# A change to a kernel

A Trainium2 kernel in Tile for eight cores. Each change is traced through the code before it is run; then its result is given, and at the end why.

## The inputs

From the reference program:

~~~python
kernel_name = 'mk_conv_seq_d1_conv_nchw512_7d1596'
_drawn_inputs = setup_float32
def setup_float32(seed: int = 0):
    np.random.seed(seed)
    _w = jnp.asarray
    def _rec_inputs():
        import jax
        import jax.numpy as jnp
        _gk = jax.random.key(0)
        x = 7.22e-05 + 1 * jax.random.normal(jax.random.fold_in(_gk, 1), (16, 512, 32, 32), jnp.float32)
        return x
    x = _rec_inputs()
    def _L0_conv_setup():
        import jax, jax.numpy as jnp
        import numpy as np
        B, C, H, W = (16, 512, 32, 32)
        GROUPS = 32
        EPS = 1e-05
        def _group_norm(x, w, b):
            Bs, Cs, Hs, Ws = x.shape
            xg = x.reshape(Bs, GROUPS, Cs // GROUPS, Hs, Ws)
            mean = xg.mean(axis=(2, 3, 4), keepdims=True)
            var = xg.var(axis=(2, 3, 4), keepdims=True)
            xn = (xg - mean) * jax.lax.rsqrt(var + EPS)
            xn = xn.reshape(Bs, Cs, Hs, Ws)
            return xn * w[None, :, None, None] + b[None, :, None, None]
        key = jax.random.key(0)
        ks = jax.random.split(key, 7)
        s = 1.0 / np.sqrt(C)
        return {'x': jax.random.normal(ks[0], (B, C, H, W), dtype=jnp.float32), 'gn_w': jnp.ones((C,), dtype=jnp.float32), 'gn_b': jnp.zeros((C,), dtype=jnp.float32), 'qkv_w': jax.random.normal(ks[1], (3 * C, C), dtype=jnp.float32) * s, 'qkv_b': jnp.zeros((3 * C,), dtype=jnp.float32), 'proj_w': jax.random.normal(ks[2], (C, C), dtype=jnp.float32) * s, 'proj_b': jnp.zeros((C,), dtype=jnp.float32)}
    _L0_conv_all = _L0_conv_setup()
    _L0_conv_in = {k: v for k, v in _L0_conv_all.items() if k in ('gn_w', 'gn_b', 'qkv_w', 'qkv_b', 'proj_w', 'proj_b', )}
    del _L0_conv_all
    return {
        "x": x,
        "L0_conv_gn_w": _L0_conv_in["gn_w"],
        "L0_conv_gn_b": _L0_conv_in["gn_b"],
        "L0_conv_qkv_w": _L0_conv_in["qkv_w"],
        "L0_conv_qkv_b": _L0_conv_in["qkv_b"],
        "L0_conv_proj_w": _L0_conv_in["proj_w"],
        "L0_conv_proj_b": _L0_conv_in["proj_b"],
    }
def setup_float32(seed=0):
    import zlib
    import numpy as np
    out = dict(_drawn_inputs(seed))
    spreads = {'L0_conv_gn_w': (1.0, 0.6),
     'L0_conv_gn_b': (0.0, 0.1),
     'L0_conv_qkv_b': (0.0, 0.1),
     'L0_conv_proj_b': (0.0, 0.1)}
    factors = {}
    for name, (base, spread) in spreads.items():
        noise = np.random.default_rng([zlib.crc32(name.encode()), seed]).standard_normal(out[name].shape)
        drawn = base * np.exp(spread * noise) if base else spread * noise
        out[name] = jnp.asarray(drawn.astype(out[name].dtype))
    for name, factor in factors.items():
        out[name] = (out[name] * factor).astype(out[name].dtype)
    return out
def setup_inputs():
    return {k: jnp.asarray(v).astype(jnp.bfloat16) for k, v in setup_float32(0).items()}
~~~

## The kernel

This version passes the check below.

~~~python
import numpy as np
import concourse.bass as bass
from concourse import mybir
from concourse.libnrt import PhysicalAddress, get_dma_mask_from_physical, logical_to_physical_core_id
BF = mybir.dt.bfloat16
F32 = mybir.dt.float32
ALU = mybir.AluOpType
ACTF = mybir.ActivationFunctionType
AX = mybir.AxisListType
ET = mybir.EngineType
EPS = 1e-5
SCALE = 1.0 / float(np.sqrt(512.0))
RANKS = ("core_a", "core_b", "hbm")
UNITS = [(0, 0, 4), (0, 4, 4), (1, 0, 4), (1, 4, 2), (1, 6, 2)]
def input_shard_spec():
    return {
        "x": (RANKS, None, None, None),
        "L0_conv_proj_w": (RANKS, None),
        "L0_conv_proj_b": (RANKS,),
    }
def _phys(arm, rank):
    base = arm.logical % 128 - arm.logical % 8
    return logical_to_physical_core_id(base + rank, arm.node_id_4, trn_type="TRN2")
def _mask(arm, src, dst):
    return get_dma_mask_from_physical(_phys(arm, src), _phys(arm, dst))
def kernel(tc, ins, outs):
    nc = tc.nc
    out = outs[0]
    ov = out[:, :, :, :].rearrange("(s b) (t p) h w -> p s b t (h w)", b=2, p=128)
    xv = ins["x"][:, :, :, :].rearrange("b (t p) h w -> p b t (h w)", p=128)
    wqkv = ins["L0_conv_qkv_w"][:, :].rearrange("(s t p) c -> p s t c", s=3, p=128)
    ident_d = nc.inline_tensor(np.eye(128, dtype=np.float32), name="ident_tab")
    g_d = nc.inline_tensor(np.kron(np.eye(8, dtype=np.float32), np.full((16, 16), 1.0 / 16, np.float32)), name="grp_tab")
    from contextlib import ExitStack
    with ExitStack() as es:
        pool = es.enter_context(tc.sbuf_pool(name="sbuf", bufs=1))
        wk = es.enter_context(tc.sbuf_pool(name="work", bufs=2))
        ps = es.enter_context(tc.psum_pool(name="ps", bufs=2))
        dram = es.enter_context(tc.tile_pool(name="dram", bufs=1, space=bass.MemoryType.DRAM))
        land0 = dram.tile([7, 2, 4, 128, 512], BF, name="land0")
        land1 = pool.tile([128, 4, 7, 1024], BF, name="land1")
        wpv = pool.tile([128, 8, 5, 64], BF, name="wpv")
        def big(name):
            return ps.tile([128, 2, 512], F32, name=name, tag="big")
        def half(name, tag):
            return ps.tile([128, 512], F32, name=name, tag=tag)
        cc = es.enter_context(tc.collective(replica_groups=[list(range(8))], shared_outs=[land0[:], land1[:], wpv[:]], sems=21))
        es.enter_context(tc.manual_schedule(engines={ET.PE, ET.DVE, ET.Activation}))
        xt = [[pool.tile([128, 1024], BF, name=f"x{b}_{t}") for t in range(4)] for b in range(2)]
        ident = pool.tile([128, 128], F32, name="ident")
        identb = pool.tile([128, 128], BF, name="identb")
        gmat = pool.tile([128, 128], F32, name="gmat")
        prm = pool.tile([20, 128], BF, name="prm")
        prmf = pool.tile([128, 20], F32, name="prmf")
        prmb = pool.tile([128, 20], BF, name="prmb")
        wqs = pool.tile([128, 4, 512], BF, name="wqs")
        wks = pool.tile([128, 4, 512], BF, name="wks")
        wvs = pool.tile([128, 4, 512], BF, name="wvs")
        wps = pool.tile([64, 512], BF, name="wps")
        bps = pool.tile([1, 64], BF, name="bps")
        ones = pool.tile([128, 512], BF, name="ones")
        nhalf = pool.tile([128, 4], F32, name="nhalf")
        st = [pool.tile([128, 3, 4], F32, name=f"st{b}") for b in range(2)]
        nc.vector.memset(ones[:], 1.0)
        nc.gpsimd.memset(nhalf[:], -0.5)
        for b in range(2):
            nc.gpsimd.memset(st[b][:], 0.0)
        nc.scalar.dma_start(out=ident[:], in_=ident_d[:, :])
        nc.scalar.dma_start(out=prm[0:4, :], in_=ins["L0_conv_gn_w"][:].rearrange("(t p) -> t p", p=128))
        nc.scalar.dma_start(out=prm[4:8, :], in_=ins["L0_conv_gn_b"][:].rearrange("(t p) -> t p", p=128))
        nc.scalar.dma_start(out=prm[8:20, :], in_=ins["L0_conv_qkv_b"][:].rearrange("(t p) -> t p", p=128))
        for t in range(4):
            nc.sync.dma_start(out=xt[0][t][:], in_=xv[:, 0, t])
        nc.scalar.dma_start(out=wqs[:, 0:2], in_=wqkv[:, 0, 0:2])
        nc.scalar.dma_start(out=wks[:, 0:2], in_=wqkv[:, 1, 0:2])
        nc.sync.dma_start(out=gmat[:], in_=g_d[:, :])
        nc.sync.dma_start(out=wqs[:, 2:4], in_=wqkv[:, 0, 2:4])
        nc.sync.dma_start(out=wks[:, 2:4], in_=wqkv[:, 1, 2:4])
        nc.sync.dma_start(out=wps[:], in_=ins["L0_conv_proj_w"][:, :])
        nc.sync.dma_start(out=wvs[:], in_=wqkv[:, 2])
        nc.sync.dma_start(out=bps[:], in_=ins["L0_conv_proj_b"][:].rearrange("(o c) -> o c", o=1))
        for t in range(4):
            nc.sync.dma_start(out=xt[1][t][:], in_=xv[:, 1, t])
        warm = half("warm", "t")
        for i in range(10):
            nc.tensor.matmul(warm[:], lhsT=ones[:, 0:128], rhs=ones[:], start=True, stop=True)
        def stats_dve(b, t):
            bs = wk.tile([128, 2, 6], F32, name="bs")
            for i in range(2):
                nc.vector.bn_stats(out=bs[:, i, :], in_=xt[b][t][:, bass.ts(i, 512)])
            nc.vector.bn_aggr(out=st[b][:, 0:2, t], in_=bs[:])
        def stats_act(b, t):
            for row, func, scale in ((0, ACTF.Copy, 1.0 / 1024), (1, ACTF.Square, 1.0 / 32)):
                junk = wk.tile([128, 1024], BF, name="junk")
                nc.scalar.activation(out=junk[:], in_=xt[b][t][:], func=func, scale=scale, accum_out=st[b][:, row, t:t + 1])
        def affine(b, n_dve):
            nc.vector.tensor_tensor(out=st[b][:, 2, 0:n_dve], in0=st[b][:, 0, 0:n_dve], in1=st[b][:, 0, 0:n_dve], op=ALU.mult)
            pg = half("pg", "t")
            nc.tensor.matmul(pg[:, 0:8], lhsT=gmat[:], rhs=st[b][:, 0:2, :].rearrange("p s t -> p (s t)"), start=True, stop=False)
            nc.tensor.matmul(pg[:, 4:8], lhsT=gmat[:], rhs=st[b][:, 2, :], start=False, stop=True)
            gs = wk.tile([128, 2, 4], F32, name="gs")
            nc.vector.tensor_copy(out=gs[:].rearrange("p s t -> p (s t)"), in_=pg[:, 0:8])
            m2 = wk.tile([128, 4], F32, name="m2")
            nc.vector.tensor_tensor(out=m2[:], in0=gs[:, 0], in1=gs[:, 0], op=ALU.mult)
            ve = wk.tile([128, 4], F32, name="ve")
            nc.vector.scalar_tensor_tensor(out=ve[:], in0=gs[:, 1], scalar=EPS, in1=m2[:], op0=ALU.add, op1=ALU.subtract)
            rs = wk.tile([128, 4], F32, name="rs")
            nc.gpsimd.tensor_tensor(out=rs[:], in0=ve[:], in1=nhalf[:], op=ALU.pow)
            ga = wk.tile([128, 4], F32, name="ga")
            nc.vector.tensor_tensor(out=ga[:], in0=rs[:], in1=prmf[:, 0:4], op=ALU.mult)
            gm = wk.tile([128, 4], F32, name="gm")
            nc.vector.tensor_tensor(out=gm[:], in0=ga[:], in1=gs[:, 0], op=ALU.mult)
            gb = wk.tile([128, 4], F32, name="gb")
            nc.vector.tensor_tensor(out=gb[:], in0=prmf[:, 4:8], in1=gm[:], op=ALU.subtract)
            return ga, gb
        hs = [[pool.tile([128, 1024], BF, name=f"h{b}_{t}") for t in range(4)] for b in range(2)]
        def norm(b, t, gab):
            nc.vector.tensor_scalar(out=hs[b][t][:], in0=xt[b][t][:], scalar1=gab[0][:, t:t + 1], scalar2=gab[1][:, t:t + 1], op0=ALU.mult, op1=ALU.add)
        for t in range(3):
            stats_dve(0, t)
        stats_act(0, 3)
        nc.gpsimd.tensor_copy(out=identb[:], in_=ident[:])
        pt = ps.tile([128, 1024], BF, name="pt", tag="o")
        nc.tensor.transpose(pt[:, 0:20], prm[:], identb[0:20, 0:20])
        nc.vector.tensor_copy(out=prmf[:], in_=pt[:, 0:20])
        nc.vector.tensor_copy(out=prmb[:], in_=pt[:, 0:20])
        amat = [pool.tile([128, 512], BF, name=f"a{j}") for j in range(4)]
        pa = [big("pa"), big("pa")]
        def a_part(ks):
            for k in ks:
                for j in range(4):
                    nc.tensor.matmul(pa[j // 2][:, j % 2], lhsT=wqs[:, k, bass.ts(j, 128)], rhs=wks[:, k], start=(k == 0), stop=(k == 3))
        a_part((0, 1))
        gab0 = affine(0, 3)
        a_part((2, 3))
        for j in range(4):
            nc.scalar.copy(out=amat[j][:], in_=pa[j // 2][:, j % 2])
        for t in range(4):
            norm(0, t, gab0)
        tb = pool.tile([128, 4], F32, name="tb")
        pq = half("pq", "o")
        for j in range(4):
            for k in range(4):
                nc.tensor.matmul(pq[:, j:j + 1], lhsT=wks[:, k, bass.ts(j, 128)], rhs=prmb[:, 8 + k:9 + k], start=(k == 0), stop=(k == 3))
        nc.vector.tensor_scalar(out=tb[:], in0=pq[:, 0:4], scalar1=SCALE, scalar2=None, op0=ALU.mult)
        def wpv_slice():
            pw = ps.tile([128, 1024], BF, name="pw", tag="o")
            for k in range(4):
                nc.tensor.transpose(pw[:, bass.ts(k, 64)], wps[:, bass.ts(k, 128)], identb[0:64, 0:64])
            wpt = pool.tile([128, 4, 64], BF, name="wpt")
            nc.vector.tensor_copy(out=wpt[:].rearrange("p k c -> p (k c)"), in_=pw[:, 0:256])
            bvb = pool.tile([128, 4, 128], BF, name="bvb")
            for k in range(4):
                nc.gpsimd.tensor_scalar(out=bvb[:, k, :], in0=ones[:, 0:128], scalar1=prmf[:, 16 + k:17 + k], scalar2=None, op0=ALU.mult)
            pv = half("pv", "o")
            for j in range(4):
                for k in range(4):
                    nc.tensor.matmul(pv[:, bass.ts(j, 64)], lhsT=wvs[:, k, bass.ts(j, 128)], rhs=wpt[:, k, :], start=(k == 0), stop=(k == 3))
            for k in range(4):
                nc.tensor.matmul(pv[:, 256:320], lhsT=bvb[:, k, :], rhs=wpt[:, k, :], start=(k == 0), stop=False)
            nc.tensor.matmul(pv[:, 256:320], lhsT=ones[0:1, 0:128], rhs=bps[:], start=False, stop=True)
            mine = pool.tile([128, 5, 64], BF, name="wpv_mine")
            nc.vector.tensor_copy(out=mine[:].rearrange("p k c -> p (k c)"), in_=pv[:, 0:320])
            inc = cc.remote_dma_broadcast_einops(wpv[:], mine[:], remote_sem=cc.sems[20], repeat="R p j c -> S p R j c")
            cc.wait_inc(cc.sems[20], inc, acquire=[wpv[:]])
        tt = {}
        def t_proj(b, j):
            tt[b, j] = pool.tile([128, 1024], BF, name=f"t{b}_{j}", tag=f"t{j}")
            pp = big("pp")
            for k in range(4):
                for i in range(2):
                    nc.tensor.matmul(pp[:, i], lhsT=amat[k][:, bass.ts(j, 128)], rhs=hs[b][k][:, bass.ts(i, 512)], start=(k == 0), stop=(k == 3))
            nc.scalar.activation(out=tt[b, j][:], in_=pp[:].rearrange("p i n -> p (i n)"), func=ACTF.Identity, bias=tb[:, j:j + 1], scale=SCALE)
        prob = {}
        diag = {}
        pT = {}
        def unit_of(i):
            for u, (b, n0, nt) in enumerate(UNITS):
                if b == i // 8 and n0 <= i % 8 < n0 + nt:
                    return u, i % 8 - n0
        def scores(i):
            b, n = i // 8, i % 8
            pp = big("pp")
            for k in range(4):
                for c in range(2):
                    nc.tensor.matmul(pp[:, c], lhsT=tt[b, k][:, bass.ts(n, 128)], rhs=hs[b][k][:, bass.ts(c, 512)], start=(k == 0), stop=(k == 3))
            flat = pp[:].rearrange("p i n -> p (i n)")
            nm = wk.tile([128, 1], F32, name="nm", bufs=4)
            nc.vector.reduce_max(out=nm[:], in_=flat, axis=AX.X, negate=True)
            prob[i] = wk.tile([128, 1024], BF, name="prob", bufs=4)
            rsum = wk.tile([128, 1], F32, name="rsum", bufs=4)
            nc.scalar.activation(out=prob[i][:], in_=flat, func=ACTF.Exp, bias=nm[:], accum_out=rsum[:])
            diag[i] = (rsum, wk.tile([128, 128], BF, name="diag", bufs=4))
        def weights(i):
            rsum, d = diag[i]
            ri = wk.tile([128, 1], F32, name="ri", bufs=4)
            nc.vector.reciprocal(out=ri[:], in_=rsum[:])
            nc.vector.tensor_scalar(out=d[:], in0=ident[:], scalar1=ri[:], scalar2=None, op0=ALU.mult)
        def flip(i):
            u, n = unit_of(i)
            if n == 0:
                pT[u] = pool.tile([128, 8, 512], BF, name=f"pT{u}", tag="pT", bufs=2)
            for g in range(2):
                pp = half("pf", "t")
                for m in range(4):
                    nc.tensor.matmul(pp[:, bass.ts(m, 128)], lhsT=prob[i][:, bass.ts(g * 4 + m, 128)], rhs=diag[i][1][:], start=True, stop=True)
                dst = pT[u][:, g * 4:g * 4 + 4, bass.ts(n, 128)]
                src = pp[:].rearrange("p (m n) -> p m n", m=4)
                if g == 0:
                    nc.scalar.copy(out=dst, in_=src)
                else:
                    nc.vector.tensor_copy(out=dst, in_=src)
        vs = {}
        def values(b, m):
            vs[b, m] = pool.tile([128, 512], BF, name=f"v{b}_{m}", tag=f"v{m}")
            pp = half("pv", "o")
            for k in range(4):
                nc.tensor.matmul(pp[:], lhsT=hs[b][k][:, bass.ts(m, 128)], rhs=wpv[:, :, k, :], start=(k == 0), stop=(k == 3))
            nc.vector.tensor_tensor(out=vs[b, m][:].rearrange("p (r c) -> p r c", r=8), in0=pp[:].rearrange("p (r c) -> p r c", r=8), in1=wpv[:, :, 4, :], op=ALU.add)
        def attend(u, j):
            b, n0, nt = UNITS[u]
            n = nt * 128
            pp = half("po", "o")
            for m in range(8):
                nc.tensor.matmul(pp[:, 0:n], lhsT=vs[b, m][:, bass.ts(j, 128)], rhs=pT[u][:, m, 0:n], start=(m == 0), stop=(m == 7))
            ot = pool.tile([128, n], BF, name=f"o{u}_{j}")
            nc.vector.tensor_tensor(out=ot[:], in0=pp[:, 0:n], in1=xt[b][j][:, n0 * 128:n0 * 128 + n], op=ALU.add)
            ship(u, j, ot)
        shipped = []
        def ship(u, j, ot):
            b, n0, nt = UNITS[u]
            n = nt * 128
            cols = bass.ds(n0 * 128, n)
            slot = cc.sems[len(shipped)]
            for arm in tc.SwitchCoreId([ET.Pool, ET.SP], n=512):
                r = arm.logical % 8
                if r == 0:
                    if not shipped:
                        cc.wait_entry_barrier(synchronizes=[land1[:]])
                    nc.sync.dma_start(out=ov[:, 0, b, j, cols], in_=ot[:])
                    total = sum(_mask(arm, s, 0).bit_count() for s in range(1, 8))
                    land = land0[:, n0 // 4, j] if b == 0 else land1[:, j, :, cols]
                    cc.wait_inc(slot, total, acquire=[land])
                    src = land.rearrange("s p n -> p s n") if b == 0 else land
                    nc.sync.dma_start(out=ov[:, 1:8, b, j, cols], in_=src)
                else:
                    pa = PhysicalAddress.from_phys(_phys(arm, 0), node_id=arm.node_id_4)
                    dst = land0[r - 1, n0 // 4, j] if b == 0 else land1[:, j, r - 1, cols]
                    cc.remote_dma(dst, ot[:], remote_sem=slot, pid=pa.pnc, routing_id=pa.rid, dma_engine_mask=_mask(arm, r, 0))
            shipped.append((u, j))
        for j in range(4):
            t_proj(0, j)
        wpv_slice()
        def step(i, back=None):
            scores(i)
            if back is not None:
                weights(back)
                flip(back)
        scores(0)
        scores(1)
        weights(0)
        scores(2)
        flip(0)
        weights(1)
        scores(3)
        flip(1)
        weights(2)
        values(0, 0)
        values(0, 1)
        flip(2)
        weights(3)
        stats_act(1, 3)
        values(0, 2)
        values(0, 3)
        flip(3)
        for m in range(4, 8):
            values(0, m)
        stats_act(1, 2)
        scores(4)
        for j in range(4):
            attend(0, j)
            if j < 2:
                stats_dve(1, j)
            if j == 1:
                weights(4)
        gab1 = affine(1, 2)
        scores(5)
        flip(4)
        weights(5)
        norm(1, 0, gab1)
        scores(6)
        flip(5)
        weights(6)
        norm(1, 1, gab1)
        scores(7)
        flip(6)
        weights(7)
        norm(1, 2, gab1)
        norm(1, 3, gab1)
        t_proj(1, 0)
        flip(7)
        for j in range(1, 4):
            t_proj(1, j)
        scores(8)
        for j in range(4):
            attend(1, j)
            if j == 1:
                weights(8)
        scores(9)
        flip(8)
        weights(9)
        scores(10)
        flip(9)
        weights(10)
        scores(11)
        flip(10)
        weights(11)
        for m in range(2):
            values(1, m)
        flip(11)
        for m in range(2, 8):
            values(1, m)
        scores(12)
        for j in range(4):
            attend(2, j)
            if j == 1:
                weights(12)
        scores(13)
        flip(12)
        weights(13)
        scores(14)
        flip(13)
        weights(14)
        scores(15)
        flip(14)
        attend(3, 0)
        weights(15)
        attend(3, 1)
        attend(3, 2)
        flip(15)
        attend(3, 3)
        for j in range(4):
            attend(4, j)
~~~

## The check

Each version is built for the chip and then run in the instruction-level simulator with its race detector on. The run must end, and the outputs must be finite and agree with the reference within bounds. A version can fail by a data race, a semaphore race, a deadlock, NaN or inf, wrong values, a read of memory that it has not written, or a refusal by the build. The simulator fills memory that was never written with NaN and refuses most reads of bytes that still belong to an earlier tile. Tile gives a tile its slot at its first write; tiles of one tag take their slots in the order in which the code first writes them, while other ready work may be reordered; a deadlock over slots is found when the kernel is built. The race detector takes semaphore waits and drains, with what follows from them, as order. Queue order serves between TensorE's matmuls and transposes, except in the row-tile case below; on another engine it does not order a compute instruction's write after an earlier compute instruction's read, whatever the distance. It also counts as data races, when nothing orders them, two engines on one PSUM bank and 32-partition quadrant, reads included; two matmuls from different row tiles of one tiling mode into one bank and quadrant; and two Pool instructions in which different Q7 cores both read or both write the same 16 partitions, the cores being counted from each operand's start partition. A wait on an engine's compute instruction covers its earlier compute instructions. Most reads of SBUF or PSUM bytes last written under another tensor's name are refused, padding included.

## Change 1, to the kernel above

~~~diff
--- before.py
+++ after.py
@@ -38,7 +38,7 @@
         ps = es.enter_context(tc.psum_pool(name="ps", bufs=2))
         dram = es.enter_context(tc.tile_pool(name="dram", bufs=1, space=bass.MemoryType.DRAM))
         land0 = dram.tile([7, 2, 4, 128, 512], BF, name="land0")
-        land1 = pool.tile([128, 4, 7, 1024], BF, name="land1")
+        land1 = pool.tile([128, 4, 8, 1024], BF, name="land1")
         wpv = pool.tile([128, 8, 5, 64], BF, name="wpv")
         def big(name):
             return ps.tile([128, 2, 512], F32, name=name, tag="big")
@@ -50,7 +50,8 @@
         ident = pool.tile([128, 128], F32, name="ident")
         identb = pool.tile([128, 128], BF, name="identb")
         gmat = pool.tile([128, 128], F32, name="gmat")
-        prm = pool.tile([20, 128], BF, name="prm")
+        prm_g = pool.tile([8, 128], BF, name="prm_g")
+        prm_q = pool.tile([12, 128], BF, name="prm_q")
         prmf = pool.tile([128, 20], F32, name="prmf")
         prmb = pool.tile([128, 20], BF, name="prmb")
         wqs = pool.tile([128, 4, 512], BF, name="wqs")
@@ -65,22 +66,23 @@
         nc.gpsimd.memset(nhalf[:], -0.5)
         for b in range(2):
             nc.gpsimd.memset(st[b][:], 0.0)
-        nc.scalar.dma_start(out=ident[:], in_=ident_d[:, :])
-        nc.scalar.dma_start(out=prm[0:4, :], in_=ins["L0_conv_gn_w"][:].rearrange("(t p) -> t p", p=128))
-        nc.scalar.dma_start(out=prm[4:8, :], in_=ins["L0_conv_gn_b"][:].rearrange("(t p) -> t p", p=128))
-        nc.scalar.dma_start(out=prm[8:20, :], in_=ins["L0_conv_qkv_b"][:].rearrange("(t p) -> t p", p=128))
         for t in range(4):
             nc.sync.dma_start(out=xt[0][t][:], in_=xv[:, 0, t])
-        nc.scalar.dma_start(out=wqs[:, 0:2], in_=wqkv[:, 0, 0:2])
-        nc.scalar.dma_start(out=wks[:, 0:2], in_=wqkv[:, 1, 0:2])
-        nc.sync.dma_start(out=gmat[:], in_=g_d[:, :])
-        nc.sync.dma_start(out=wqs[:, 2:4], in_=wqkv[:, 0, 2:4])
-        nc.sync.dma_start(out=wks[:, 2:4], in_=wqkv[:, 1, 2:4])
+        nc.scalar.dma_start(out=ident[:], in_=ident_d[:, :])
+        nc.scalar.dma_start(out=prm_g[0:4, :], in_=ins["L0_conv_gn_w"][:].rearrange("(t p) -> t p", p=128))
+        nc.scalar.dma_start(out=prm_g[4:8, :], in_=ins["L0_conv_gn_b"][:].rearrange("(t p) -> t p", p=128))
+        nc.scalar.dma_start(out=gmat[:], in_=g_d[:, :])
+        for ks in (slice(0, 2), slice(2, 3), slice(3, 4)):
+            nc.sync.dma_start(out=wqs[:, ks], in_=wqkv[:, 0, ks])
+            nc.sync.dma_start(out=wks[:, ks], in_=wqkv[:, 1, ks])
+        nc.sync.dma_start(out=prm_q[:], in_=ins["L0_conv_qkv_b"][:].rearrange("(t p) -> t p", p=128))
         nc.sync.dma_start(out=wps[:], in_=ins["L0_conv_proj_w"][:, :])
         nc.sync.dma_start(out=wvs[:], in_=wqkv[:, 2])
         nc.sync.dma_start(out=bps[:], in_=ins["L0_conv_proj_b"][:].rearrange("(o c) -> o c", o=1))
         for t in range(4):
             nc.sync.dma_start(out=xt[1][t][:], in_=xv[:, 1, t])
+        junk0 = pool.tile([128, 4], F32, name="junk0")
+        nc.scalar.activation(out=junk0[:], in_=nhalf[:], func=ACTF.Exp)
         warm = half("warm", "t")
         for i in range(10):
             nc.tensor.matmul(warm[:], lhsT=ones[:, 0:128], rhs=ones[:], start=True, stop=True)
@@ -98,32 +100,36 @@
             pg = half("pg", "t")
             nc.tensor.matmul(pg[:, 0:8], lhsT=gmat[:], rhs=st[b][:, 0:2, :].rearrange("p s t -> p (s t)"), start=True, stop=False)
             nc.tensor.matmul(pg[:, 4:8], lhsT=gmat[:], rhs=st[b][:, 2, :], start=False, stop=True)
-            gs = wk.tile([128, 2, 4], F32, name="gs")
-            nc.vector.tensor_copy(out=gs[:].rearrange("p s t -> p (s t)"), in_=pg[:, 0:8])
+            gs = wk.tile([128, 4], F32, name="gs")
+            nc.vector.tensor_copy(out=gs[:], in_=pg[:, 0:4])
             m2 = wk.tile([128, 4], F32, name="m2")
-            nc.vector.tensor_tensor(out=m2[:], in0=gs[:, 0], in1=gs[:, 0], op=ALU.mult)
+            nc.vector.tensor_tensor(out=m2[:], in0=gs[:], in1=pg[:, 0:4], op=ALU.mult)
             ve = wk.tile([128, 4], F32, name="ve")
-            nc.vector.scalar_tensor_tensor(out=ve[:], in0=gs[:, 1], scalar=EPS, in1=m2[:], op0=ALU.add, op1=ALU.subtract)
+            nc.vector.scalar_tensor_tensor(out=ve[:], in0=pg[:, 4:8], scalar=EPS, in1=m2[:], op0=ALU.add, op1=ALU.subtract)
             rs = wk.tile([128, 4], F32, name="rs")
             nc.gpsimd.tensor_tensor(out=rs[:], in0=ve[:], in1=nhalf[:], op=ALU.pow)
             ga = wk.tile([128, 4], F32, name="ga")
             nc.vector.tensor_tensor(out=ga[:], in0=rs[:], in1=prmf[:, 0:4], op=ALU.mult)
             gm = wk.tile([128, 4], F32, name="gm")
-            nc.vector.tensor_tensor(out=gm[:], in0=ga[:], in1=gs[:, 0], op=ALU.mult)
+            nc.vector.tensor_tensor(out=gm[:], in0=ga[:], in1=gs[:], op=ALU.mult)
             gb = wk.tile([128, 4], F32, name="gb")
             nc.vector.tensor_tensor(out=gb[:], in0=prmf[:, 4:8], in1=gm[:], op=ALU.subtract)
             return ga, gb
         hs = [[pool.tile([128, 1024], BF, name=f"h{b}_{t}") for t in range(4)] for b in range(2)]
         def norm(b, t, gab):
             nc.vector.tensor_scalar(out=hs[b][t][:], in0=xt[b][t][:], scalar1=gab[0][:, t:t + 1], scalar2=gab[1][:, t:t + 1], op0=ALU.mult, op1=ALU.add)
-        for t in range(3):
-            stats_dve(0, t)
+        nc.gpsimd.tensor_copy(out=identb[:], in_=ident[:])
+        def to_columns(src, rows, first):
+            pt = ps.tile([128, 1024], BF, name="pt", tag="o")
+            nc.tensor.transpose(pt[:, 0:rows], src[:], identb[0:rows, 0:rows])
+            nc.vector.tensor_copy(out=prmf[:, first:first + rows], in_=pt[:, 0:rows])
+            if first:
+                nc.vector.tensor_copy(out=prmb[:, first:first + rows], in_=pt[:, 0:rows])
+        stats_dve(0, 0)
+        stats_dve(0, 1)
+        to_columns(prm_g, 8, 0)
+        stats_dve(0, 2)
         stats_act(0, 3)
-        nc.gpsimd.tensor_copy(out=identb[:], in_=ident[:])
-        pt = ps.tile([128, 1024], BF, name="pt", tag="o")
-        nc.tensor.transpose(pt[:, 0:20], prm[:], identb[0:20, 0:20])
-        nc.vector.tensor_copy(out=prmf[:], in_=pt[:, 0:20])
-        nc.vector.tensor_copy(out=prmb[:], in_=pt[:, 0:20])
         amat = [pool.tile([128, 512], BF, name=f"a{j}") for j in range(4)]
         pa = [big("pa"), big("pa")]
         def a_part(ks):
@@ -132,7 +138,9 @@
                     nc.tensor.matmul(pa[j // 2][:, j % 2], lhsT=wqs[:, k, bass.ts(j, 128)], rhs=wks[:, k], start=(k == 0), stop=(k == 3))
         a_part((0, 1))
         gab0 = affine(0, 3)
-        a_part((2, 3))
+        a_part((2,))
+        a_part((3,))
+        to_columns(prm_q, 12, 8)
         for j in range(4):
             nc.scalar.copy(out=amat[j][:], in_=pa[j // 2][:, j % 2])
         for t in range(4):
@@ -143,15 +151,16 @@
             for k in range(4):
                 nc.tensor.matmul(pq[:, j:j + 1], lhsT=wks[:, k, bass.ts(j, 128)], rhs=prmb[:, 8 + k:9 + k], start=(k == 0), stop=(k == 3))
         nc.vector.tensor_scalar(out=tb[:], in0=pq[:, 0:4], scalar1=SCALE, scalar2=None, op0=ALU.mult)
-        def wpv_slice():
+        wpt = pool.tile([128, 4, 64], BF, name="wpt")
+        bvb = pool.tile([128, 4, 128], BF, name="bvb")
+        def wpv_a():
             pw = ps.tile([128, 1024], BF, name="pw", tag="o")
             for k in range(4):
                 nc.tensor.transpose(pw[:, bass.ts(k, 64)], wps[:, bass.ts(k, 128)], identb[0:64, 0:64])
-            wpt = pool.tile([128, 4, 64], BF, name="wpt")
             nc.vector.tensor_copy(out=wpt[:].rearrange("p k c -> p (k c)"), in_=pw[:, 0:256])
-            bvb = pool.tile([128, 4, 128], BF, name="bvb")
             for k in range(4):
                 nc.gpsimd.tensor_scalar(out=bvb[:, k, :], in0=ones[:, 0:128], scalar1=prmf[:, 16 + k:17 + k], scalar2=None, op0=ALU.mult)
+        def wpv_b():
             pv = half("pv", "o")
             for j in range(4):
                 for k in range(4):
@@ -178,7 +187,7 @@
             for u, (b, n0, nt) in enumerate(UNITS):
                 if b == i // 8 and n0 <= i % 8 < n0 + nt:
                     return u, i % 8 - n0
-        def scores(i):
+        def scores(i, back=None):
             b, n = i // 8, i % 8
             pp = big("pp")
             for k in range(4):
@@ -187,6 +196,8 @@
             flat = pp[:].rearrange("p i n -> p (i n)")
             nm = wk.tile([128, 1], F32, name="nm", bufs=4)
             nc.vector.reduce_max(out=nm[:], in_=flat, axis=AX.X, negate=True)
+            if back is not None:
+                flip(back)
             prob[i] = wk.tile([128, 1024], BF, name="prob", bufs=4)
             rsum = wk.tile([128, 1], F32, name="rsum", bufs=4)
             nc.scalar.activation(out=prob[i][:], in_=flat, func=ACTF.Exp, bias=nm[:], accum_out=rsum[:])
@@ -223,8 +234,8 @@
             pp = half("po", "o")
             for m in range(8):
                 nc.tensor.matmul(pp[:, 0:n], lhsT=vs[b, m][:, bass.ts(j, 128)], rhs=pT[u][:, m, 0:n], start=(m == 0), stop=(m == 7))
-            ot = pool.tile([128, n], BF, name=f"o{u}_{j}")
-            nc.vector.tensor_tensor(out=ot[:], in0=pp[:, 0:n], in1=xt[b][j][:, n0 * 128:n0 * 128 + n], op=ALU.add)
+            ot = pool.tile([128, n], BF, name=f"o{u}_{j}")[:] if b == 0 else land1[:, j, 0, n0 * 128:n0 * 128 + n]
+            nc.vector.tensor_tensor(out=ot, in0=pp[:, 0:n], in1=xt[b][j][:, n0 * 128:n0 * 128 + n], op=ALU.add)
             ship(u, j, ot)
         shipped = []
         def ship(u, j, ot):
@@ -237,105 +248,97 @@
                 if r == 0:
                     if not shipped:
                         cc.wait_entry_barrier(synchronizes=[land1[:]])
-                    nc.sync.dma_start(out=ov[:, 0, b, j, cols], in_=ot[:])
+                    if b == 0:
+                        nc.sync.dma_start(out=ov[:, 0, b, j, cols], in_=ot)
                     total = sum(_mask(arm, s, 0).bit_count() for s in range(1, 8))
-                    land = land0[:, n0 // 4, j] if b == 0 else land1[:, j, :, cols]
+                    land = land0[:, n0 // 4, j] if b == 0 else land1[:, j, 1:8, cols]
                     cc.wait_inc(slot, total, acquire=[land])
-                    src = land.rearrange("s p n -> p s n") if b == 0 else land
-                    nc.sync.dma_start(out=ov[:, 1:8, b, j, cols], in_=src)
+                    if b == 0:
+                        nc.sync.dma_start(out=ov[:, 1:8, b, j, cols], in_=land.rearrange("s p n -> p s n"))
+                    else:
+                        nc.sync.dma_start(out=ov[:, :, b, j, cols], in_=land1[:, j, :, cols])
                 else:
                     pa = PhysicalAddress.from_phys(_phys(arm, 0), node_id=arm.node_id_4)
-                    dst = land0[r - 1, n0 // 4, j] if b == 0 else land1[:, j, r - 1, cols]
-                    cc.remote_dma(dst, ot[:], remote_sem=slot, pid=pa.pnc, routing_id=pa.rid, dma_engine_mask=_mask(arm, r, 0))
+                    dst = land0[r - 1, n0 // 4, j] if b == 0 else land1[:, j, r, cols]
+                    cc.remote_dma(dst, ot, remote_sem=slot, pid=pa.pnc, routing_id=pa.rid, dma_engine_mask=_mask(arm, r, 0))
             shipped.append((u, j))
-        for j in range(4):
+        def V(b, *ms):
+            for m in ms:
+                values(b, m)
+        def S(i, back=None):
+            scores(i, back)
+        for j in range(3):
             t_proj(0, j)
-        wpv_slice()
-        def step(i, back=None):
-            scores(i)
-            if back is not None:
-                weights(back)
-                flip(back)
-        scores(0)
-        scores(1)
+        wpv_a()
+        t_proj(0, 3)
+        S(0)
+        wpv_b()
         weights(0)
-        scores(2)
-        flip(0)
+        S(1, 0)
         weights(1)
-        scores(3)
-        flip(1)
+        stats_act(1, 3)
+        S(2, 1)
         weights(2)
-        values(0, 0)
-        values(0, 1)
-        flip(2)
+        stats_dve(1, 0)
+        S(3, 2)
+        V(0, 0, 1)
         weights(3)
-        stats_act(1, 3)
-        values(0, 2)
-        values(0, 3)
-        flip(3)
-        for m in range(4, 8):
-            values(0, m)
+        stats_dve(1, 1)
+        S(4, 3)
+        V(0, 2, 3)
+        weights(4)
         stats_act(1, 2)
-        scores(4)
-        for j in range(4):
-            attend(0, j)
-            if j < 2:
-                stats_dve(1, j)
-            if j == 1:
-                weights(4)
+        S(5, 4)
+        V(0, 4, 5)
+        weights(5)
         gab1 = affine(1, 2)
-        scores(5)
-        flip(4)
-        weights(5)
+        S(6, 5)
+        V(0, 6, 7)
+        weights(6)
         norm(1, 0, gab1)
-        scores(6)
-        flip(5)
-        weights(6)
         norm(1, 1, gab1)
-        scores(7)
-        flip(6)
+        S(7, 6)
+        attend(0, 0)
         weights(7)
         norm(1, 2, gab1)
         norm(1, 3, gab1)
         t_proj(1, 0)
         flip(7)
-        for j in range(1, 4):
-            t_proj(1, j)
-        scores(8)
-        for j in range(4):
-            attend(1, j)
-            if j == 1:
-                weights(8)
-        scores(9)
-        flip(8)
+        attend(0, 1)
+        t_proj(1, 1)
+        attend(0, 2)
+        t_proj(1, 2)
+        attend(0, 3)
+        t_proj(1, 3)
+        attend(1, 0)
+        S(8)
+        attend(1, 1)
+        weights(8)
+        S(9, 8)
+        attend(1, 2)
         weights(9)
-        scores(10)
-        flip(9)
+        S(10, 9)
+        attend(1, 3)
         weights(10)
-        scores(11)
-        flip(10)
+        S(11, 10)
+        V(1, 0, 1, 2)
         weights(11)
-        for m in range(2):
-            values(1, m)
         flip(11)
-        for m in range(2, 8):
-            values(1, m)
-        scores(12)
-        for j in range(4):
-            attend(2, j)
-            if j == 1:
-                weights(12)
-        scores(13)
-        flip(12)
+        V(1, 3, 4, 5, 6, 7)
+        attend(2, 0)
+        S(12)
+        attend(2, 1)
+        weights(12)
+        S(13, 12)
+        attend(2, 2)
         weights(13)
-        scores(14)
-        flip(13)
+        S(14, 13)
+        attend(2, 3)
         weights(14)
-        scores(15)
-        flip(14)
+        S(15, 14)
         attend(3, 0)
+        attend(3, 1)
         weights(15)
-        attend(3, 1)
         attend(3, 2)
         flip(15)
         attend(3, 3)
~~~

### Trace

1. Hunks in order.
 - `land1` grows from 7 to 8 slots in SBUF.
 - `prm` splits into `prm_g` (8 rows) and `prm_q` (12 rows).
 - The loads are reordered, and `wqs`/`wks` come in slices 0:2, 2:3 and 3:4. A new `junk0` takes an Exp of `nhalf`.
 - `affine` reads `pg` (tag "t") directly, and `gs` is [128,4].
 - `to_columns` (tag "o") replaces the single transpose, and `a_part` runs 2 and 3 singly.
 - `wpv_slice` splits into `wpv_a` and `wpv_b`.
 - `scores` takes `back` and calls `flip` before Exp.
 - `attend` for b=1 writes `land1[:, j, 0, ...]`. `ship` uses slot r and stores all eight slots in one DMA.
 - The main sequence is reordered, which touches tags big, t, o, pT, v{m}, t{j}, prob and diag.

2. Space. `land1` goes from 57344 to 65536 bytes, +8192. The `o` tiles of b=1 disappear: unit 2 gave 4×1024 and units 3 and 4 gave 8×512, so −8192. `prm_q` adds 256 and `junk0` a padded sliver. The whole sum is near 181000 bytes, against about 208 KiB usable. PSUM tags remain big 4 banks, t 2 and o 2.

3. Parameters. `prm_g[0:4]` and `prm_g[4:8]` are both written before `to_columns(prm_g, 8, 0)`, which writes `prmf[:, 0:8]`. `affine(0, 3)` reads exactly `prmf[:, 0:4]` and `prmf[:, 4:8]`. `to_columns(prm_q, 12, 8)` writes `prmf` and `prmb` columns 8:20. Later readers are `prmb[:, 8 + k:9 + k]` (8..11) and `prmf[:, 16 + k:17 + k]` (16..19). Is an unwritten column of `prmb` read? Columns 0:8 are never written under `if first:`, but no line reads them.

4. Transpose shapes: in [8,128], identity [8,8], out [128,8]; then 12. A bf16 transpose fills PSUM two 2-byte slots at a time; 8 and 12 are even, start at column 0 and have unit step, so each element lands where named. `identb` is now made on Pool before the first `to_columns`, and `ident` has its DMA earlier.

5. `junk0`: the input `nhalf` is memset on Pool earlier, Exp(-0.5) is finite, and nothing reads the result. Tile orders ACT after the memset.

6. `affine`. `m2` has in0 `gs` in SBUF and in1 `pg[:, 0:4]`; `ve` has in0 `pg[:, 4:8]` and in1 `m2`. The Trainium skill allows a VectorE instruction at most one tensor input from PSUM, and each has one. The Pool `pow` reads only `ve` and `nhalf`, both SBUF, so Pool stays off PSUM. `gm` uses `gs[:]`, the mean. The algebra is unchanged: E + EPS − mean². The `pg` slot is freed after `ve`, before a later PE write into that slot.

7. `a_part((2,))` and `a_part((3,))`: four groups, each with its own bank of `pa`; start at k=0, stop at k=3. `to_columns(prm_q)` uses an "o" bank, so no group's has_written bits are cleared. `ks` in the load loop holds slices; `a_part` has its own parameter.

8. `wpv_a` writes `wpt` and `bvb`, and `wpv_b` reads them later. `wpv_b`, with `cc.wait_inc(cc.sems[20], inc, acquire=[wpv[:]])`, is called after `S(0)` and before `V(0, 0, 1)`. The first `values` thus follows the acquire.

9. `scores(i, back)`. Trip `S(1, 0)`: PE scores 1; DVE max; `flip(0)` needs `prob[0]` (Exp of S(0)) and `diag[0]` (the preceding `weights(0)`); then ACT runs Exp 1. Can ACT block? Its g=0 copy waits for PE flip 0, which waits for Exp 0 and DVE `weights(0)`, all earlier in every queue. Middle trip `S(9, 8)`: `weights(8)` precedes it. Last trip `S(15, 14)`: `weights(14)` precedes it. Then `weights(15)`, `flip(15)`. Tiles 7 and 11 are flipped by explicit calls. `big` holds two slots; scores i+1 needs the slot of scores i−1, whose Exp is already queued earlier.

10. Tag order.
 - pT (2 slots): pT2 is first written by `flip(8)` in `S(9, 8)`, after `attend(0, 3)`. pT3 comes in `S(13, 12)`, after `attend(1, 3)`. pT4 comes in `S(15, 14)`, after `attend(2, 3)`.
 - v{m}: `V(1, 0, 1, 2)` follows `attend(1, 3)`.
 - t{j}: `t_proj(1, 0)` follows `S(7, 6)`, the last reader of `tt[0, *]`.
 - prob and diag (4 slots): at most two are live.
 The written order is itself a workable schedule, so no slot cycle appears.

11. Data before use. `attend(0, 0)` has vs[0,0..7] from the four V calls. `attend(1, 0)` follows `flip(7)`. `norm(1, *)` follows `affine(1, 2)`, which follows stats 0 and 1 on DVE and 3 and 2 on ACT. `attend(2, 0)` follows `V(1, 3, ..., 7)` and `flip(11)`. `attend(3, 0)` follows `flip(13)`.

12. Ship numbering. `len(shipped)` gives 0..19 in the order (0,0)..(4,3), unchanged, so each sender's slot equals core 0's slot and sem 20 stays separate. Totals still sum ranks 1..7.

13. New `land1` accesses. On core 0, DVE writes slot 0; ranks 1..7 write slots 1..7 by `dst = ... land1[:, j, r, cols]`. Columns are 0:512, 512:768 and 768:1024 for units 2, 3 and 4. Do two writers share bytes? None: slots differ between cores and columns differ between units. On a core r≠0, no peer targets its `land1`, since the pid is always rank 0; there DVE writes slot 0 and the remote DMA reads it, a dependency Tile sees through the tile `land1`.

14. The store `ov[:, :, b, j, cols]` is [128,8,n], from `land1[:, j, :, cols]` [128,8,n]. Rank r is s=r, so slot r lands in batch pair r; slot 0 is core 0's own. The bytes were written by DVE (slot 0) and acquired by `cc.wait_inc(slot, total, acquire=[land])` for 1:8. The removed own-slot store for b=1 took its DVE wait along; the merged store reads slot 0 and draws that dependency itself. b=0 keeps its store with `ot` already an AP.

15. Could a coarse overlap test hang? If the unit 2 store blocked DVE's unit 3 write to the same j, DVE would wait for peers' unit 2 data. Peers need nothing from core 0 for that, since the wpv broadcast was earlier. The entry barrier sits in the first ship, before any DVE write to `land1`. Pool work of `affine(1, 2)` now comes before every ship.

16. Weighing: no fault was found. The riskiest new access is the local DVE write into shared `land1` slot 0 with the store of all eight slots; distinct slots plus `acquire=[land]` and the tile dependency close it. How the builder treats local writes to a shared output is not visible in the printed lines. The forecast is a pass.

Verdict before the run: it passes the check (chance of passing: 83 in 100).

### Result

The version passed the check.

## Why change 1 passed

A near version was refused by the build:

~~~text
AssertionError: tensor_tensor: in0 and in1 cannot both be in PSUM; an instruction reads at most one non-scalar input from PSUM (copy one to SBUF first)
~~~

From that version to this one:

~~~diff
--- before.py
+++ after.py
@@ -101,6 +101,8 @@
             nc.tensor.matmul(pg[:, 0:8], lhsT=gmat[:], rhs=st[b][:, 0:2, :].rearrange("p s t -> p (s t)"), start=True, stop=False)
             nc.tensor.matmul(pg[:, 4:8], lhsT=gmat[:], rhs=st[b][:, 2, :], start=False, stop=True)
+            gs = wk.tile([128, 4], F32, name="gs")
+            nc.vector.tensor_copy(out=gs[:], in_=pg[:, 0:4])
             m2 = wk.tile([128, 4], F32, name="m2")
-            nc.vector.tensor_tensor(out=m2[:], in0=pg[:, 0:4], in1=pg[:, 0:4], op=ALU.mult)
+            nc.vector.tensor_tensor(out=m2[:], in0=gs[:], in1=pg[:, 0:4], op=ALU.mult)
             ve = wk.tile([128, 4], F32, name="ve")
             nc.vector.scalar_tensor_tensor(out=ve[:], in0=pg[:, 4:8], scalar=EPS, in1=m2[:], op0=ALU.add, op1=ALU.subtract)
@@ -110,5 +112,5 @@
             nc.vector.tensor_tensor(out=ga[:], in0=rs[:], in1=prmf[:, 0:4], op=ALU.mult)
             gm = wk.tile([128, 4], F32, name="gm")
-            nc.vector.tensor_tensor(out=gm[:], in0=ga[:], in1=pg[:, 0:4], op=ALU.mult)
+            nc.vector.tensor_tensor(out=gm[:], in0=ga[:], in1=gs[:], op=ALU.mult)
             gb = wk.tile([128, 4], F32, name="gb")
             nc.vector.tensor_tensor(out=gb[:], in0=prmf[:, 4:8], in1=gm[:], op=ALU.subtract)
~~~

The place most easily broken is `affine`, where the change lets VectorE read the group statistics straight from the PSUM tile `pg`. Squaring the mean needs that value on both inputs. The deciding rule, stated by the message and by the Trainium skill's PSUM page, is that one VectorE instruction takes at most one tensor input from PSUM.

`nc.vector.tensor_copy(out=gs[:], in_=pg[:, 0:4])` keeps it. Then `m2` has `in0=gs[:]` in SBUF and only `in1=pg[:, 0:4]` in PSUM; `ve` has only `in0=pg[:, 4:8]` there.

The near version lacked the copy and had `in0=pg[:, 0:4], in1=pg[:, 0:4]`, which the build refused as "in0 and in1 cannot both be in PSUM". Its `gm` line also took `pg[:, 0:4]`, but with `ga` in SBUF it broke no such rule.

The other risk, core 0 writing slot 0 of the shared `land1`, holds because peers write `land1[:, j, r, cols]` with r from 1 to 7, and the store of all eight slots waits through `acquire=[land]` on 1:8 and through the tile dependency on slot 0. Here `acquire=[land]` holds later accesses of slots 1:8, and DVE writes slot 0, so it leaves those DVE writes free.

On a chip. No chip run of this version is shown, and a pass in the simulator leaves that open.

The trace in hindsight. The forecast was right. Step 6 decided it: it counted one PSUM input in `m2` and one in `ve`, the exact point on which the near version failed. Steps 13 and 14 correctly closed the landing buffer.

Step 10's bound for `prob` and `diag`, "at most two are live", holds: each tile's `flip` stands in the code before the Exp that writes the next `prob` tile, inside `scores` or, for tiles 7 and 11, as a call before `S(8)` and `S(12)`.

The pass settles step 15's doubt about a hang and step 16's about local writes to a shared output.

To carry over. When a change drops a PSUM-to-SBUF copy so that VectorE reads PSUM directly, count the PSUM tensor inputs of each instruction that used the copy, squares above all, since both inputs then name the same tile.
